# A change to a kernel

A Trainium2 kernel in raw Bass. Each change is traced through the code before it is run; then its result is given, and at the end why.

## The inputs

The reference program's inputs, by name, type and shape:

~~~text
L0_attn_x: float32 [4, 512, 128]
L0_attn_w_qkv: float32 [128, 384]
L0_attn_w_proj: float32 [128, 128]
L0_ffn_Wg: float32 [8, 128, 128]
L0_ffn_Wu: float32 [8, 128, 128]
L0_ffn_Wd: float32 [8, 128, 128]
L0_ffn_Wr: float32 [128, 8]
L0_ffn_temperature: float32 [1]
L1_attn_Wq: float32 [128, 128]
L1_attn_bq: float32 [128]
L1_attn_Wk: float32 [128, 128]
L1_attn_bk: float32 [128]
L1_attn_Wv: float32 [128, 128]
L1_attn_bv: float32 [128]
L1_attn_Wo: float32 [128, 128]
L1_attn_bo: float32 [128]
L1_ffn_router_w: float32 [32, 128]
L1_ffn_router_bias: float32 [32]
L1_ffn_gate_w: float32 [32, 128, 128]
L1_ffn_up_w: float32 [32, 128, 128]
L1_ffn_down_w: float32 [32, 128, 128]
L1_ffn_sgate_w: float32 [512, 128]
L1_ffn_sup_w: float32 [512, 128]
L1_ffn_sdown_w: float32 [128, 512]
~~~

## The kernel

This version passes the check below.

~~~python
import math
from contextlib import ExitStack, contextmanager
import numpy as np
import concourse.bass as bass
from concourse import mybir
F32 = mybir.dt.float32
F32R = mybir.dt.float32r
U32 = mybir.dt.uint32
ALU = mybir.AluOpType
ACT = mybir.ActivationFunctionType
AX = mybir.AxisListType.X
P = 128
class Track:
    def __init__(self, sem, step=1):
        self.sem, self.step = sem, step
        self.base, self.local, self.per_iter, self.i = 0, 0, None, None
    def now(self):
        if self.i is None:
            return self.sem, self.base + self.local
        return self.sem, self.i * self.per_iter + (self.base + self.local)
    def mark(self, instruction):
        instruction.then_inc(self.sem, self.step)
        self.local += self.step
        return self.now()
def need(engine, *values):
    for sem, value in values:
        if sem is not None and not (isinstance(value, int) and value <= 0):
            engine.wait_ge(sem, value)
def skew(n, *stages):
    for t in range(n + len(stages) - 1):
        for k, stage in enumerate(stages):
            if 0 <= t - k < n:
                stage(t - k)
@contextmanager
def loop(nc, count, marks):
    with nc.Fori(0, count) as i:
        for t, n in marks.items():
            t.base, t.local, t.per_iter, t.i = t.base + t.local, 0, n * t.step, i
        yield i
        wrong = {t.sem.name: t.local // t.step for t, n in marks.items() if t.local != n * t.step}
        assert not wrong, f"marks per iteration: {wrong}"
        for t in marks:
            t.base, t.local, t.i = t.base + count * t.per_iter, 0, None
def build(nc, a, out):
    B, S, D = a["x"].shape
    T = B * S
    NT = T // P
    TB = S // P
    GW = 4 * P
    NG = T // GW
    PE, DVE, SCL, POOL, SP = nc.tensor, nc.vector, nc.scalar, nc.gpsimd, nc.sync
    with ExitStack() as ctx:
        tracks = {}
        def sb(name, shape, dt=F32):
            return ctx.enter_context(nc.sbuf_tensor(name, shape, dt))
        def track(name, step=1):
            if name not in tracks:
                tracks[name] = Track(ctx.enter_context(nc.semaphore(name)), step)
            return tracks[name]
        for name in LOOP_TRACKS:
            t = track(name, 16 if "load" in name else 1)
            SP.sem_inc(t.sem, t.step)
            t.local = t.step
        nc.all_engine_barrier()
        bank = [ctx.enter_context(nc.psum_tensor(f"bank{n}", [P, 512], F32)) for n in range(8)]
        x = sb("x", [P, NT, D])
        xn = sb("xn", [P, NT, D])
        xnT = sb("xnT", [P, T])
        ident = sb("ident", [P, P])
        ident2 = sb("ident2", [P, 64])
        headmask = sb("headmask", [P, 16])
        blockones = sb("blockones", [P, P])
        iota_e = sb("iota_e", [P, 32])
        stats = sb("stats", [P, NT, 6])
        mv = sb("mv", [P, NT, 2])
        rstd = sb("rstd", [P, NT])
        s_x = track("x_loaded", 16)
        s_w = track("small_loaded", 16)
        s_c = track("const_pool")
        s_cv = track("const_dve")
        xr = a["x"].rearrange("b (t p) d -> p (b t) d", p=P)
        s_x.mark(SP.dma_start(x[:, :, :], xr))
        def load(name, shape, src):
            t = sb(name, shape)
            s_w.mark(SCL.dma_start(t[:], src))
            return t
        Wr0 = load("Wr0", [D, 8], a["Wr"])
        temp = load("temp", [P, 1], a["temp"].rearrange("(o a) -> o a", o=1).broadcast_to([P, 1]))
        wqkv = load("wqkv", [D, 3 * D], a["wqkv"])
        wproj = load("wproj", [D, D], a["wproj"])
        Wr1 = load("Wr1", [D, 32], a["WrT"])
        rbias = load("rbias", [P, 32], a["rbias"].rearrange("(o a) -> o a", o=1).broadcast_to([P, 32]))
        wq1, wk1, wv1, wo1 = (load(n, [D, D], a[n]) for n in ("Wq", "Wk", "Wv", "Wo"))
        bq1, bk1 = (load(n, [D, 1], a[n].rearrange("(d o) -> d o", o=1)) for n in ("bq", "bk"))
        bv1, bo1 = (load(n, [P, D], a[n].rearrange("(o d) -> o d", o=1).broadcast_to([P, D])) for n in ("bv", "bo"))
        s_c.mark(POOL.memset(ident[:, :], 0.0))
        s_c.mark(POOL.memset(ident2[:, :], 0.0))
        s_c.mark(POOL.memset(headmask[:, :], 1.0))
        s_c.mark(POOL.iota(iota_e[:, :], pattern=[[1, 32]], base=0, channel_multiplier=0,
                           allow_small_or_imprecise_dtypes=True))
        need(POOL, s_c.now())
        s_c.mark(POOL.affine_select(out=ident[:, :], in_=ident[:, :], compare_op=ALU.not_equal, fill=1.0,
                                    base=0, pattern=[[-1, P]], channel_multiplier=1))
        for base in (0, -64):
            s_c.mark(POOL.affine_select(out=ident2[:, :], in_=ident2[:, :], compare_op=ALU.not_equal, fill=1.0,
                                        base=base, pattern=[[-1, 64]], channel_multiplier=1))
            need(POOL, s_c.now())
        s_c.mark(POOL.affine_select(out=headmask[:, :], in_=headmask[:, :], compare_op=ALU.is_ge, fill=0.0,
                                    base=0, pattern=[[-8, 16]], channel_multiplier=1))
        need(POOL, s_c.now())
        s_c.mark(POOL.affine_select(out=headmask[:, :], in_=headmask[:, :], compare_op=ALU.is_ge, fill=0.0,
                                    base=7, pattern=[[8, 16]], channel_multiplier=-1))
        mhalf = sb("mhalf", [P, NT])
        s_c.mark(POOL.memset(mhalf[:, :], -0.5))
        s_cv.mark(DVE.memset(blockones[0:64, 0:64], 1.0))
        s_cv.mark(DVE.memset(blockones[0:64, 64:P], 0.0))
        s_cv.mark(DVE.memset(blockones[64:P, 0:64], 0.0))
        s_cv.mark(DVE.memset(blockones[64:P, 64:P], 1.0))
        need(DVE, s_w.now())
        s_cv.mark(DVE.reciprocal(temp[:, 0:1], temp[:, 0:1]))
        for e in (PE, SCL, DVE):
            need(e, s_c.now(), s_cv.now(), s_w.now(), s_x.now())
        need(POOL, s_cv.now(), s_w.now(), s_x.now())
        s_res = track("x_updated")
        s_ln = {n: track(f"ln_{n}") for n in ("stats", "pow", "norm", "transposed", "evacuated")}
        def layernorm_T(updated, then=lambda g, xT_at: None, banks=(bank[6], bank[7])):
            done, pow_at = [None] * NG, [None] * NG
            def statistics(g):
                ts = range(4 * g, 4 * g + 4)
                need(DVE, updated[g])
                for t in ts:
                    v = s_ln["stats"].mark(DVE.bn_stats(out=stats[:, t, :], in_=x[:, t, :]))
                need(DVE, v)
                for t in ts:
                    v = s_ln["stats"].mark(DVE.bn_aggr(out=mv[:, t, :], in_=stats[:, t, :]))
                need(DVE, v)
                r = rstd[:, 4 * g:4 * g + 4]
                need(POOL, s_ln["stats"].mark(DVE.tensor_scalar(r, mv[:, 4 * g:4 * g + 4, 1], 1e-5, None, ALU.add)))
                pow_at[g] = s_ln["pow"].mark(POOL.tensor_tensor(r, r, mhalf[:, 4 * g:4 * g + 4], ALU.pow))
            def normalise(g):
                need(DVE, pow_at[g])
                if g == 0:
                    need(DVE, s_ln["transposed"].now())
                for t in range(4 * g, 4 * g + 4):
                    v = s_ln["norm"].mark(DVE.tensor_scalar(xn[:, t, :], x[:, t, :], mv[:, t, 0:1], rstd[:, t:t + 1],
                                                            ALU.subtract, ALU.mult))
                b = banks[g % 2]
                need(PE, v, updated[g], done[g - 2] if g > 1 else (None, 0))
                for t in range(4 * g, 4 * g + 4):
                    last = PE.transpose(b[:, t % 4 * P:(t % 4 + 1) * P], xn[:, t, :], ident[:, :])
                need(SCL, s_ln["transposed"].mark(last))
                done[g] = s_ln["evacuated"].mark(SCL.copy(xnT[:, g * GW:(g + 1) * GW], b[:, :]))
            skew(NG, statistics, normalise, lambda g: then(g, done[g]))
            return done
        x_high, x_low = sb("x_high", [P, T], F32R), sb("x_low", [P, T], F32R)
        w_high, w_low = ([sb(f"w_{n}{p}", [P, 2, P], F32R) for p in range(2)] for n in ("high", "low"))
        s_split = track("split")
        s_high = track("x_high_made")
        def split_x(g, xT_at):
            cols = slice(g * GW, (g + 1) * GW)
            need(SCL, xT_at)
            need(POOL, s_high.mark(SCL.copy(x_high[:, cols], xnT[:, cols])))
            return s_split.mark(POOL.tensor_tensor(x_low[:, cols], xnT[:, cols], x_high[:, cols], ALU.subtract))
        wbuf = [sb(f"wbuf{p}", [P, 3, P]) for p in range(2)]
        sg = [sb(f"sg{p}", [P, GW]) for p in range(2)]
        hT = [sb(f"hT{p}", [P, GW]) for p in range(2)]
        wtab = sb("wtab", [P, NT, 32])
        NE = 4
        def expert_loop(E, weights, shared, x_at, logits_read, route, route_steps):
            ld = [track(f"expert_load{p}", 16) for p in range(2)]
            ws = [track(f"expert_split{p}") for p in range(2)]
            gate, up, down = track("expert_gate"), track("expert_up"), track("expert_down")
            silu, hid, acc = track("expert_silu"), track("expert_hidden"), s_res
            psG, psU = bank[0:2], bank[2:4]
            first_row = NE if shared else 0
            def earlier(at, n):
                return at[0], at[1] - n
            def load(row, p):
                need(SP, down.now())
                ld[p].mark(SP.dma_start(wbuf[p][:, :, :], weights[bass.ds(row, 1), :, :, :]
                                        .rearrange("o p k n -> p (o k) n")))
            def split_w(p):
                need(DVE, ld[p].now())
                need(DVE, ws[p].mark(DVE.tensor_copy(w_high[p][:, :, :], wbuf[p][:, 0:2, :])))
                ws[p].mark(DVE.tensor_tensor(w_low[p][:, :, :], wbuf[p][:, 0:2, :], w_high[p][:, :, :], ALU.subtract))
            def product3(ps, p, n, cols):
                PE.matmul(ps, w_high[p][:, n, :], x_high[:, cols], start=True, stop=False)
                PE.matmul(ps, w_high[p][:, n, :], x_low[:, cols], start=False, stop=False)
                return PE.matmul(ps, w_low[p][:, n, :], x_high[:, cols], start=False, stop=True)
            def gate_up(p, g, q, gate_free, up_free, *inputs):
                cols = slice(g * GW, (g + 1) * GW)
                need(PE, gate_free, *inputs)
                gate.mark(product3(psG[q][:, :], p, 0, cols))
                need(PE, up_free)
                up.mark(product3(psU[q][:, :], p, 1, cols))
            def block(i, shared_block=False, first=False, last=False):
                SI, HI, DN, AC = [silu.now()], [hid.now()], [down.now()], [acc.now()]
                pending, ends = None, []
                psO = bank[4:8] if shared_block else bank[4:6]
                def add(m, g, ps, d):
                    need(DVE, d)
                    xg = x[:, 4 * g:4 * g + 4, :]
                    if shared_block:
                        last_add = DVE.scalar_tensor_tensor(out=xg, in0=ps[:, :].rearrange("p (j d) -> p j d", d=D),
                                                            scalar=0.5, in1=xg, op0=ALU.mult, op1=ALU.add)
                    else:
                        for j in range(4):
                            t = 4 * g + j
                            last_add = DVE.scalar_tensor_tensor(
                                out=x[:, t, :], in0=ps[:, j * P:(j + 1) * P], scalar=wtab[:, t, bass.ds(i * NE + m, 1)],
                                in1=x[:, t, :], op0=ALU.mult, op1=ALU.add)
                    AC.append(acc.mark(last_add))
                    ends.append(AC[-1])
                if first:
                    split_w(0)
                    gate_up(0, 0, 0, (None, 0), (None, 0), x_at[0], ws[0].now())
                for s in range(4 * NE):
                    m, g = divmod(s, 4)
                    p, q = m % 2, s % 2
                    G, U = gate.now(), up.now()
                    if first:
                        for _ in range(route_steps[s]):
                            next(route, None)
                    n = s + 1
                    if not (last and n == 4 * NE):
                        inputs = [ws[n // 4 % 2].now()] if n % 4 == 0 else []
                        if first and n < 4:
                            inputs.append(x_at[n])
                        gate_up(n // 4 % 2, n % 4, n % 2, SI[-1], logits_read if first and n == 1 else HI[-1], *inputs)
                    need(SCL, G, HI[-2] if s else earlier(HI[0], 1))
                    SI.append(silu.mark(SCL.activation(sg[q][:, :], psG[q][:, :], ACT.Silu)))
                    need(DVE, SI[-1], U, DN[-2] if s else earlier(DN[0], 1))
                    HI.append(hid.mark(DVE.tensor_tensor(hT[q][:, :], sg[q][:, :], psU[q][:, :], ALU.mult)))
                    ps = psO[g] if shared_block else psO[q]
                    need(PE, HI[-1])
                    if not shared_block:
                        need(PE, AC[s - 1] if s else earlier(AC[0], 1))
                    for j in range(4):
                        flags = (dict(start=m == j == 0, stop=m == j == NE - 1, skip_group_check=True) if shared_block
                                 else dict(start=True, stop=True))
                        last_product = PE.matmul(ps[:, j * P:(j + 1) * P], hT[q][:, j * P:(j + 1) * P], wbuf[p][:, 2, :], **flags)
                    DN.append(down.mark(last_product))
                    if pending:
                        add(*pending)
                    pending = (m, g, ps, DN[-1]) if not shared_block or m == NE - 1 else None
                    if g == 2 and not (last and m == NE - 1):
                        split_w(1 - p)
                    if g == 3 and not (last and m >= NE - 2):
                        load((0 if shared_block else i * NE + first_row) + m + 2, p)
                add(*pending)
                return ends[-NG:]
            load(0, 0)
            load(1, 1)
            if shared:
                block(0, shared_block=True, first=True)
            else:
                block(0, first=True)
            for _ in route:
                pass
            done_blocks = 0 if shared else 1
            blocks = E // NE
            per_block = {gate: 16, up: 16, down: 16, silu: 16, hid: 16, acc: 16, ld[0]: 2, ld[1]: 2, ws[0]: 4, ws[1]: 4}
            if blocks - 1 > done_blocks:
                with loop(nc, blocks - 1 - done_blocks, per_block) as i:
                    block(i)
            return block(blocks - 1, last=True)
        r = {n: sb(f"r_{n}", [P, NT, 32]) for n in ("a", "b", "c", "d")}
        top = sb("top", [P, NT, 8])
        topi = sb("topi", [P, NT, 8], U32)
        topf = sb("topf", [P, NT, 8])
        red = {n: sb(f"red_{n}", [P, NT]) for n in ("a", "b", "c", "d")}
        def chained(tr, engine, instruction):
            v = tr.mark(instruction)
            need(engine, v)
            return v
        def routed_layernorm(W, E, updated):
            x_at, lg = [], []
            def group(g, xT_at):
                need(PE, xT_at, updated[-1])
                for t in range(4 * g, 4 * g + 4):
                    last = PE.matmul(bank[3][:, t * E:(t + 1) * E], xnT[:, t * P:(t + 1) * P], W[:, :], start=True, stop=True)
                lg.append(track("route_logits").mark(last))
                x_at.append(split_x(g, xT_at))
            layernorm_T(updated, group)
            return x_at, lg[-1]
        def bcast(ap2, n):
            return ap2.unsqueeze(2).broadcast_to([P, NT, n])
        ROUTE0 = [24, 100] + [0] * (4 * NE - 2)
        ROUTE1 = [3] * (4 * NE)
        def top_mask(tr, scores, E, k, mask, tmp):
            for t in range(NT):
                v = tr.mark(DVE.max(out=top[:, t, :], in_=scores[:, t, 0:E]))
                if t % 4 == 3:
                    yield
            need(DVE, v)
            for t in range(NT):
                v = tr.mark(DVE.max_index(out=topi[:, t, :], in_max=top[:, t, :], in_values=scores[:, t, 0:E]))
                if t % 4 == 3:
                    yield
            need(DVE, v)
            chained(tr, DVE, DVE.tensor_copy(topf[:, :, :], topi[:, :, :]))
            yield
            io = iota_e[:, 0:E].unsqueeze(1).broadcast_to([P, NT, E])
            for n in range(k):
                dst = mask if n == 0 else tmp
                chained(tr, DVE, DVE.tensor_tensor(dst[:, :, 0:E], io, bcast(topf[:, :, n], E), ALU.is_equal))
                yield
                if n:
                    chained(tr, DVE, DVE.tensor_tensor(mask[:, :, 0:E], mask[:, :, 0:E], tmp[:, :, 0:E], ALU.add))
                    yield
        def ffn0(updated):
            E = 8
            CENTER, LOWER, UPPER = 1.0 / math.e, 0.5 - math.log(4.0 / 3.0), 0.5
            x_at, lg = routed_layernorm(Wr0, E, updated)
            dv, ac = track("route_dve"), track("route_act")
            z, inh, w, fb = (r[n][:, :, 0:E] for n in "abcd")
            ps = bank[3][:, 0:NT * E].rearrange("p (t e) -> p t e", e=E)
            need(DVE, lg)
            c = lambda ins: chained(dv, DVE, ins)
            logits_read = dv.mark(DVE.tensor_scalar(z, ps, temp[:, 0:1], None, ALU.mult))
            need(SCL, logits_read)
            sigmoid_at = ac.mark(SCL.activation(z, z, ACT.Exp, scale=-1.0))
            def route():
                need(DVE, sigmoid_at)
                c(DVE.tensor_scalar(z, z, 1.0, None, ALU.add))
                yield
                c(DVE.reciprocal(inh, z))
                yield
                c(DVE.tensor_scalar(z, inh, CENTER, None, ALU.subtract))
                yield
                c(DVE.tensor_scalar(w, z, -1.0, None, ALU.mult))
                yield
                v = c(DVE.tensor_tensor(z, z, w, ALU.max))
                yield
                need(SCL, v)
                ac.mark(SCL.activation(w, z, ACT.Exp, scale=-10.0))
                v = ac.mark(SCL.activation(fb, z, ACT.Exp, scale=-1.0 / 0.3))
                need(DVE, v)
                c(DVE.tensor_scalar(z, inh, LOWER, None, ALU.is_ge))
                yield
                c(DVE.tensor_tensor(w, w, z, ALU.mult))
                yield
                c(DVE.tensor_scalar(z, inh, UPPER, None, ALU.is_le))
                yield
                c(DVE.tensor_tensor(w, w, z, ALU.mult))
                yield
                c(DVE.tensor_reduce(out=red["a"][:, :], in_=w, axis=AX, op=ALU.add))
                yield
                c(DVE.tensor_scalar(red["a"][:, :], red["a"][:, :], 1e-8, None, ALU.is_lt))
                yield
                c(DVE.tensor_scalar(red["b"][:, :], red["a"][:, :], -1.0, 1.0, ALU.mult, ALU.add))
                yield
                yield from top_mask(dv, r["d"], E, 2, r["a"], r["b"])
                c(DVE.tensor_tensor(fb, fb, z, ALU.mult))
                yield
                c(DVE.tensor_reduce(out=red["c"][:, :], in_=fb, axis=AX, op=ALU.add))
                yield
                c(DVE.tensor_scalar(red["c"][:, :], red["c"][:, :], 1e-8, None, ALU.max))
                yield
                c(DVE.reciprocal(red["c"][:, :], red["c"][:, :]))
                yield
                c(DVE.tensor_tensor(red["c"][:, :], red["c"][:, :], red["a"][:, :], ALU.mult))
                yield
                c(DVE.tensor_tensor(fb, fb, bcast(red["c"][:, :], E), ALU.mult))
                yield
                c(DVE.tensor_tensor(w, w, bcast(red["b"][:, :], E), ALU.mult))
                yield
                c(DVE.tensor_tensor(w, w, fb, ALU.add))
                yield
                c(DVE.tensor_reduce(out=red["c"][:, :], in_=w, axis=AX, op=ALU.add))
                yield
                c(DVE.tensor_scalar(red["c"][:, :], red["c"][:, :], 1e-8, None, ALU.max))
                yield
                c(DVE.reciprocal(red["c"][:, :], red["c"][:, :]))
                yield
                c(DVE.tensor_scalar(red["c"][:, :], red["c"][:, :], 0.5, None, ALU.mult))
                yield
                v = c(DVE.tensor_tensor(wtab[:, :, 0:E], w, bcast(red["c"][:, :], E), ALU.mult))
                yield
            return expert_loop(E, a["ffn0_w"], False, x_at, logits_read, route(), ROUTE0)
        def ffn1(updated):
            E = 32
            x_at, lg = routed_layernorm(Wr1, E, updated)
            dv, ac = track("route_dve"), track("route_act")
            z, w, sc = (r[n][:, :, :] for n in "abd")
            ps = bank[3][:, 0:NT * E].rearrange("p (t e) -> p t e", e=E)
            need(DVE, lg)
            c = lambda ins: chained(dv, DVE, ins)
            logits_read = c(DVE.tensor_tensor(z, ps, rbias[:, :].unsqueeze(1).broadcast_to([P, NT, E]), ALU.add))
            def route():
                c(DVE.tensor_reduce(out=red["a"][:, :], in_=z, axis=AX, op=ALU.max))
                yield
                v = c(DVE.tensor_tensor(z, z, bcast(red["a"][:, :], E), ALU.subtract))
                yield
                need(SCL, v)
                v = ac.mark(SCL.activation(z, z, ACT.Exp))
                need(DVE, v)
                c(DVE.tensor_reduce(out=red["a"][:, :], in_=z, axis=AX, op=ALU.add))
                yield
                c(DVE.reciprocal(red["a"][:, :], red["a"][:, :]))
                yield
                c(DVE.tensor_tensor(sc, z, bcast(red["a"][:, :], E), ALU.mult))
                yield
                yield from top_mask(dv, r["d"], E, 4, r["a"], r["b"])
                c(DVE.tensor_tensor(sc, sc, z, ALU.mult))
                yield
                c(DVE.tensor_reduce(out=red["a"][:, :], in_=sc, axis=AX, op=ALU.add))
                yield
                c(DVE.tensor_scalar(red["a"][:, :], red["a"][:, :], 1e-12, None, ALU.max))
                yield
                c(DVE.reciprocal(red["a"][:, :], red["a"][:, :]))
                yield
                c(DVE.tensor_scalar(red["a"][:, :], red["a"][:, :], 0.5, None, ALU.mult))
                yield
                c(DVE.tensor_tensor(wtab[:, :, 0:E], sc, bcast(red["a"][:, :], E), ALU.mult))
                yield
            return expert_loop(E, a["ffn1_w"], True, x_at, logits_read, route(), ROUTE1)
        H, HD, M = 16, 8, 64
        NK = H // 2
        R = S // M
        qT, kT = sb("qT", [P, T]), sb("kT", [P, T])
        v_sb = sb("v_sb", [P, NT, D])
        klm, qlm = sb("klm", [P, B, M]), sb("qlm", [P, B, M])
        QB, KB = sb("QB", [P, B, H * M]), sb("KB", [P, B, H * M])
        m1 = [sb(f"m1_{p}", [P, NK]) for p in range(2)]
        r1 = sb("r1", [P, NK, 2])
        E3, E3T = sg + [sb("E3_2", [P, GW])], hT
        m3, s3 = sb("m3", [P, B, NK]), sb("s3", [P, B, NK])
        m2, s2, rden = sb("m2", [P, NK]), sb("s2", [P, NK]), sb("rden", [P, B, NK])
        K = [sb(f"K{b}", [P, NK, M]) for b in range(B)]
        KT = sb("KT", [P, NK, M])
        E1 = [sb(f"E1_{p}", [P, H * M]) for p in range(2)]
        E1T = [sb(f"E1T_{p}", [P, NK, P]) for p in range(2)]
        TC = M + HD
        A, Q = ([sb(f"{n}{b}", [P, NK, TC]) for b in range(B)] for n in ("A", "Q"))
        y = [A[b][:, :, M:TC] for b in range(B)]
        A_part = [sb(f"A_part{b}", [P, NK, M]) for b in range(B)]
        y_part = [sb(f"y_part{b}", [P, NK, HD]) for b in range(B)]
        BD = E1T + [e[:, :].rearrange("p (k c) -> p k c", c=P) for e in E1]
        WC = 2 * HD + 2
        WB = sb("WB", [P, B, NK, WC])
        sv = [sb(f"sv{p}", [P, D]) for p in range(2)]
        svT = [sb(f"svT{p}", [P, D]) for p in range(2)]
        HALF = [slice(0, 64), slice(64, P)]
        pe, dv, ac, po = track("attn_pe"), track("attn_dve"), track("attn_act"), track("attn_pool")
        newton = [{n: track(f"newton{b}_{n}") for n in ("pe", "dve", "act")} for b in range(B)]
        def V(ins):
            return chained(dv, DVE, ins)
        def m8(ap2):
            return ap2.unsqueeze(2).broadcast_to([P, NK, M])
        def pv(b):
            return b[:, :].rearrange("p (k m) -> p k m", m=M)
        def pairs(ap2):
            return ap2.unsqueeze(1).broadcast_to([P, NK, M])
        def attn0_constants():
            chained(po, POOL, POOL.memset(WB[:, :, :, :], 0.0))
            need(POOL, po.now())
            chained(po, POOL, POOL.memset(WB[0:64, :, :, 2 * HD:2 * HD + 1], 1.0))
            v = chained(po, POOL, POOL.memset(WB[64:P, :, :, 2 * HD + 1:WC], 1.0))
            for bd in BD:
                v = chained(po, POOL, POOL.memset(bd[:, :, :], 0.0))
            for e in (DVE, SCL, PE):
                need(e, v)
        def attn0(updated):
            xT = layernorm_T(updated)
            for e in (DVE, SCL, PE, POOL):
                need(e, updated[-1])
            q_at, k_at, v_at, QB_at, KB_at, klm_at, proj = ([None] * B for _ in range(7))
            free = {}
            def project(b):
                cols = slice(b * S, (b + 1) * S)
                bq, bk, bv = bank[3 * (b % 2)], bank[3 * (b % 2) + 1], bank[3 * (b % 2) + 2]
                need(PE, xT[b], *free.get(b - 2, ()))
                pq = pe.mark(PE.matmul(bq[:, :], wqkv[:, 0:D], xnT[:, cols], start=True, stop=True))
                pk = pe.mark(PE.matmul(bk[:, :], wqkv[:, D:2 * D], xnT[:, cols], start=True, stop=True))
                for j in range(TB):
                    t = b * TB + j
                    last = PE.matmul(bv[:, j * P:(j + 1) * P], xnT[:, t * P:(t + 1) * P], wqkv[:, 2 * D:3 * D],
                                     start=True, stop=True)
                pvv = pe.mark(last)
                need(SCL, pq)
                q_at[b] = ac.mark(SCL.mul(qT[:, cols], bq[:, :], HD ** -0.5))
                need(DVE, pk)
                k_at[b] = dv.mark(DVE.tensor_copy(kT[:, cols], bk[:, :]))
                need(SCL, pvv)
                v_at[b] = ac.mark(SCL.copy(v_sb[:, b * TB:(b + 1) * TB, :], bv[:, :].rearrange("p (j d) -> p j d", d=D)))
                free[b] = (q_at[b], k_at[b], v_at[b])
            def landmarks(b):
                cols = slice(b * S, (b + 1) * S)
                need(DVE, q_at[b], k_at[b])
                for src, lm in ((qT, qlm), (kT, klm)):
                    dv.mark(DVE.tensor_reduce(out=lm[:, b, :], in_=src[:, cols].rearrange("p (m r) -> p m r", r=R), axis=AX, op=ALU.add))
                need(DVE, dv.now())
                for lm in (qlm, klm):
                    klm_at[b] = dv.mark(DVE.tensor_scalar(lm[:, b, :], lm[:, b, :], 1.0 / R, None, ALU.mult))
                need(DVE, dv.now())
                need(POOL, dv.now())
                hm = headmask[:, :].unsqueeze(2).broadcast_to([P, H, M])
                for eng, tr, lm, dst, at in ((DVE, dv, qlm, QB, QB_at), (POOL, po, klm, KB, KB_at)):
                    at[b] = chained(tr, eng, eng.tensor_tensor(dst[:, b, :].rearrange("p (h m) -> p h m", m=M),
                                                      lm[:, b, :].unsqueeze(1).broadcast_to([P, H, M]), hm, ALU.mult))
            skew(B, project, landmarks)
            Qp = lambda b, k: QB[:, b, k * 2 * M:(k + 1) * 2 * M]
            e3_at, e3T_free, s_free, t_free, sc_at, tr_at, kv_done = {}, {}, {}, {}, {}, {}, {}
            bankK, bank2 = bank[4], bank[5]
            fronts = (q_at[-1], k_at[-1], v_at[-1])
            def scores3(i):
                b, k = divmod(i, NK)
                need(PE, QB_at[b], k_at[b], s_free.get(i - 2, fronts[0]), fronts[1], fronts[2])
                sc_at[i] = pe.mark(PE.matmul(bank[i % 2][:, :], Qp(b, k), kT[:, b * S:(b + 1) * S], start=True, stop=True))
                need(DVE, sc_at[i])
                v = dv.mark(DVE.tensor_reduce(out=m3[:, b, k:k + 1], in_=bank[i % 2][:, :], axis=AX, op=ALU.max, negate=True))
                need(SCL, v, tr_at.get(i - 3, (None, 0)))
                e3_at[i] = s_free[i] = ac.mark(SCL.activation(E3[i % 3][:, :], bank[i % 2][:, :], ACT.Exp,
                                                              bias=m3[:, b, k:k + 1], accum_out=s3[:, b, k:k + 1]))
            def transpose3(i):
                b, k = divmod(i, NK)
                bt = bank[2 + i % 2]
                need(PE, e3_at[i], t_free.get(i - 2, (None, 0)))
                for j in range(TB):
                    last = PE.transpose(bt[:, j * P:(j + 1) * P], E3[i % 3][:, j * P:(j + 1) * P], ident[:, :])
                tr_at[i] = pe.mark(last)
                eng, tr = ((SCL, ac), (DVE, dv))[i % 2]
                need(eng, tr_at[i], kv_done.get(i - 2, (None, 0)))
                cp = SCL.copy(E3T[i % 2][:, :], bt[:, :]) if eng is SCL else DVE.tensor_copy(E3T[i % 2][:, :], bt[:, :])
                t_free[i] = tr.mark(cp)
            def values3(i):
                b, k = divmod(i, NK)
                need(PE, t_free[i])
                for j in range(TB):
                    last = PE.matmul(bankK[:, (b * NK + k) * 16:(b * NK + k + 1) * 16], E3T[i % 2][:, j * P:(j + 1) * P],
                                     v_sb[:, b * TB + j, k * 16:(k + 1) * 16], start=(j == 0), stop=(j == TB - 1))
                kv_done[i] = pe.mark(last)
            k2 = {}
            def kernel2(i):
                b, step = divmod(i, NK)
                kc = K[b]
                if step == 0:
                    need(PE, k2.get("A", fronts[2]), klm_at[b])
                    for k in range(NK):
                        last = PE.matmul(bank2[:, k * M:(k + 1) * M], Qp(b, k), klm[:, b, :], start=True, stop=True)
                    need(DVE, pe.mark(last))
                    V(DVE.tensor_reduce(out=m2[:, :], in_=pv(bank2), axis=AX, op=ALU.max))
                    k2["sub"] = dv.mark(DVE.tensor_tensor(kc[:, :, :], pv(bank2), m8(m2[:, :]), ALU.subtract))
                elif step == 1:
                    need(SCL, k2["sub"])
                    k2["exp"] = ac.mark(SCL.activation(kc[:, :, :], kc[:, :, :], ACT.Exp))
                elif step == 2:
                    need(DVE, k2["exp"])
                    V(DVE.tensor_reduce(out=s2[:, :], in_=kc[:, :, :], axis=AX, op=ALU.add))
                    V(DVE.reciprocal(s2[:, :], s2[:, :]))
                    k2["K"] = dv.mark(DVE.tensor_tensor(kc[:, :, :], kc[:, :, :], m8(s2[:, :]), ALU.mult))
                elif step == 4:
                    need(PE, k2["K"], k2["sub"], k2.get("KT", (None, 0)))
                    k2["sum"] = pe.mark(PE.matmul(bank2[:, :], blockones[:, :], kc[:, :, :], start=True, stop=True))
                    for k in range(NK):
                        for r in HALF:
                            last = PE.matmul(bank[6][r, k * M:(k + 1) * M], kc[r, k, :], ident2[r, :], start=True, stop=True)
                    k2["kt"] = pe.mark(last)
                    need(DVE, k2["sum"])
                    V(DVE.tensor_reduce(out=rden[:, b, :], in_=pv(bank2), axis=AX, op=ALU.max))
                    k2["rden"] = V(DVE.reciprocal(rden[:, b, :], rden[:, b, :]))
                    need(SCL, k2["kt"])
                    k2["KT"] = ac.mark(SCL.copy(KT[:, :, :], pv(bank[6])))
                elif step == 6:
                    need(PE, k2["KT"], k2["rden"])
                    for k in range(NK):
                        for r in HALF:
                            last = PE.matmul(bank2[r, k * M:(k + 1) * M], KT[r, k, :], KT[r, k, :], start=True, stop=True)
                    need(DVE, pe.mark(last))
                    k2["A"] = V(DVE.tensor_tensor(A[b][:, :, 0:M], pv(bank2), m8(rden[:, b, :]), ALU.mult))
                    need(POOL, k2["A"])
                    for h, r in enumerate(HALF):
                        k2["BD"] = po.mark(POOL.tensor_copy(BD[b][r, :, M * h:M * h + M], A[b][r, :, 0:M]))
            skew(B * NK, scores3, lambda i: None, transpose3, values3, kernel2)
            need(DVE, kv_done[B * NK - 1], ac.now())
            V(DVE.reciprocal(s3[:, :, :], s3[:, :, :]))
            kv = bankK[:, :].rearrange("p (g d) -> p g d", d=2 * HD)
            for h, r in enumerate(HALF):
                for b in range(B):
                    y_at = V(DVE.tensor_tensor(A[b][r, :, M:TC], kv[r, b * NK:(b + 1) * NK, HD * h:HD * h + HD],
                                        s3[r, b, :].unsqueeze(2).broadcast_to([64, NK, HD]), ALU.mult))
            need(PE, y_at, k2["BD"])
            need(SCL, y_at, k2["BD"])
            def mat(b, h):
                return bank[b + 4 * h][:, 0:4 * TC].rearrange("p (k c) -> p k c", c=TC)[:, :, 0:M]
            def vec(b, h):
                return bank[b + 4 * h][:, 0:4 * TC].rearrange("p (k c) -> p k c", c=TC)[:, :, M:TC]
            def square(b, X):
                for k in range(NK):
                    c = k % 4 * TC
                    last = PE.matmul(bank[b + 4 * (k // 4)][:, c:c + TC], BD[b][:, k, :], X[:, k, :], start=True, stop=True)
                return newton[b]["pe"].mark(last)
            def times_vectors(b, X):
                for k in range(NK):
                    for r in HALF:
                        c = k % 4 * TC
                        last = PE.matmul(bank[b + 4 * (k // 4)][r, c + M:c + TC], X[r, k, 0:M], X[r, k, M:TC],
                                         start=True, stop=True)
                return newton[b]["pe"].mark(last)
            def block_diagonal(b, X, at):
                need(SCL, at)
                for h, r in enumerate(HALF):
                    last = SCL.copy(BD[b][r, :, M * h:M * h + M], X[r, :, 0:M])
                newton[b]["act"].mark(last)
            def combine(out, in0, scalar, in1, op1):
                return DVE.scalar_tensor_tensor(out=out, in0=in0, scalar=scalar, in1=in1, op0=ALU.mult, op1=op1)
            def newton_step(last_step):
                for b in range(B):
                    need(PE, newton[b]["dve"].now(), newton[b]["act"].now())
                    sq = square(b, A[b])
                    if not last_step:
                        need(SCL, newton[b]["dve"].now())
                        A_part_at = newton[b]["act"].mark(SCL.mul(A_part[b][:, :, :], A[b][:, :, 0:M], 13 / 4))
                    need(DVE, sq)
                    for h in range(2):
                        ks = slice(4 * h, 4 * h + 4)
                        last = combine(Q[b][:, ks, 0:M], A[b][:, ks, 0:M], -3.5, mat(b, h), ALU.add)
                    Q_at = newton[b]["dve"].mark(last)
                    if not last_step:
                        block_diagonal(b, Q[b], Q_at)
                        need(DVE, A_part_at)
                    for h in range(2):
                        ks = slice(4 * h, 4 * h + 4)
                        combine(Q[b][:, ks, M:TC], y[b][:, ks, :], 3.5, vec(b, h), ALU.subtract)
                        last = combine(y_part[b][:, ks, :], y[b][:, ks, :], 13 / 2.75, vec(b, h), ALU.subtract)
                        if not last_step:
                            last = combine(A_part[b][:, ks, :], mat(b, h), -2.75 / 4, A_part[b][:, ks, :], ALU.add)
                    newton[b]["dve"].mark(last)
                for b in range(B):
                    need(PE, newton[b]["dve"].now(), newton[b]["act"].now())
                    need(DVE, times_vectors(b, Q[b]) if last_step else square(b, Q[b]))
                    if not last_step:
                        for h in range(2):
                            ks = slice(4 * h, 4 * h + 4)
                            last = combine(A[b][:, ks, 0:M], mat(b, h), -0.25, A_part[b][:, ks, :], ALU.add)
                        block_diagonal(b, A[b], newton[b]["dve"].mark(last))
                    for h in range(2):
                        ks = slice(4 * h, 4 * h + 4)
                        last = combine(y[b][:, ks, :], y_part[b][:, ks, :], 2.75, vec(b, h), ALU.add)
                    need(DVE, newton[b]["dve"].mark(last))
            for n in range(6):
                newton_step(n == 5)
            for b in range(B):
                need(PE, newton[b]["dve"].now())
                for k in range(NK):
                    for r in HALF:
                        last = PE.matmul(bank[b][r, k * HD:(k + 1) * HD], K[b][r, k, :], A[b][r, k, M:TC], start=True, stop=True)
                need(DVE, pe.mark(last))
                for h, r in enumerate(HALF):
                    WB_at = dv.mark(DVE.scalar_tensor_tensor(
                        out=WB[r, b, :, HD * h:HD * h + HD], in0=bank[b][r, 0:NK * HD].rearrange("p (k d) -> p k d", d=HD),
                        scalar=0.25 ** 6, in1=rden[r, b, :].unsqueeze(2).broadcast_to([64, NK, HD]), op0=ALU.mult, op1=ALU.mult))
            need(PE, dv.now(), *(n["dve"].now() for n in newton))
            e1_at, h_free, c_done, t1_free, sv_done, sv_free, svT_done, svT_ev, pr_done = ({} for _ in range(9))
            def scores1(t):
                b, j = divmod(t, TB)
                need(PE, KB_at[b], q_at[b])
                for h in range(2):
                    i = 2 * t + h
                    need(PE, h_free.get(i - 3, (None, 0)))
                    at = pe.mark(PE.matmul(bank[i % 3][:, :], qT[:, t * P:(t + 1) * P], KB[:, b, h * 512:(h + 1) * 512], start=True, stop=True))
                    need(DVE, at, c_done.get(t - 2, (None, 0)))
                    V(DVE.tensor_reduce(out=m1[h][:, :], in_=pv(bank[i % 3]), axis=AX, op=ALU.max))
                    h_free[i] = dv.mark(DVE.tensor_tensor(E1[t % 2][:, h * 512:(h + 1) * 512].rearrange("p (k m) -> p k m", m=M),
                                                          pv(bank[i % 3]), m8(m1[h][:, :]), ALU.subtract))
                    need(SCL, h_free[i])
                    e1_at[t] = ac.mark(SCL.activation(E1[t % 2][:, h * 512:(h + 1) * 512], E1[t % 2][:, h * 512:(h + 1) * 512], ACT.Exp))
            def transpose1(t):
                need(PE, e1_at[t])
                for h in range(2):
                    need(PE, t1_free.get((t - 1, h), (None, 0)))
                    for k in range(4):
                        last = PE.transpose(bank[3 + h][:, k * P:(k + 1) * P], E1[t % 2][:, (4 * h + k) * P:(4 * h + k + 1) * P], ident[:, :])
                    c_done[t] = pe.mark(last)
                    need(SCL, c_done[t], sv_done.get(t - 2, (None, 0)))
                    t1_free[t, h] = ac.mark(SCL.copy(E1T[t % 2][:, 4 * h:4 * h + 4, :], bank[3 + h][:, :].rearrange("p (k t) -> p k t", t=P)))
            def values1(t):
                b = t // TB
                need(PE, t1_free[t, 1], sv_free.get(t - 1, (None, 0)))
                for k in range(NK):
                    last = PE.matmul(bank[5][:, k * WC:(k + 1) * WC], E1T[t % 2][:, k, :], WB[:, b, k, :], start=True, stop=True)
                sv_done[t] = pe.mark(last)
                o = bank[5][:, 0:NK * WC].rearrange("p (k c) -> p k c", c=WC)
                need(DVE, sv_done[t], svT_done.get(t - 2, (None, 0)))
                V(DVE.reciprocal(r1[:, :, :], o[:, :, 2 * HD:WC]))
                sv_free[t] = dv.mark(DVE.tensor_tensor(sv[t % 2][:, :].rearrange("p (k h d) -> p k h d", h=2, d=HD),
                                                       o[:, :, 0:2 * HD].rearrange("p k (h d) -> p k h d", d=HD),
                                                       r1[:, :, :].unsqueeze(3).broadcast_to([P, NK, 2, HD]), ALU.mult))
            def transpose_sv(t):
                need(PE, sv_free[t], svT_ev.get(t - 1, (None, 0)))
                svT_done[t] = pe.mark(PE.transpose(bank[6][:, 0:P], sv[t % 2][:, :], ident[:, :]))
                need(SCL, svT_done[t], pr_done.get(t - 2, (None, 0)))
                svT_ev[t] = ac.mark(SCL.copy(svT[t % 2][:, :], bank[6][:, 0:P]))
            res = {}
            def output(t):
                need(PE, svT_ev[t], res.get(t - 1, (None, 0)))
                pr_done[t] = pe.mark(PE.matmul(bank[7][:, 0:D], svT[t % 2][:, :], wproj[:, :], start=True, stop=True))
                need(DVE, pr_done[t])
                res[t] = s_res.mark(DVE.tensor_tensor(x[:, t, :], bank[7][:, 0:D], x[:, t, :], ALU.add))
            skew(NT, scores1, transpose1, values1, transpose_sv, output)
            return [res[TB * b + TB - 1] for b in range(B)]
        NW = 2 * S // P - 1
        Ew = [sb(f"Ew{p}", [P, P]) for p in range(3)]
        EwT = [sb(f"EwT{p}", [P, P]) for p in range(2)]
        mw, sw = sb("mw", [P, B * NW]), sb("sw", [P, B * NW])
        bqs = sb("bqs", [P, 1])
        oT = [sb(f"oT{p}", [P, S]) for p in range(2)]
        ORDER = [w for w in range(0, NW, 2)] + [w for w in range(1, NW, 2)]
        def attn1(updated):
            SC = 1.0 / math.sqrt(8.0)
            xT = layernorm_T(updated)
            for e in (DVE, SCL, PE, POOL):
                need(e, updated[-1])
            vw = QB
            V(DVE.tensor_scalar(bqs[:, :], bq1[:, :], SC, None, ALU.mult))
            need(SCL, dv.now())
            q_at, k_at, v_at = ([None] * B for _ in range(3))
            def project(b):
                cols = slice(b * S, (b + 1) * S)
                need(PE, xT[b])
                if b:
                    need(PE, q_at[b - 1], k_at[b - 1])
                pq = pe.mark(PE.matmul(bank[0][:, :], wq1[:, :], xnT[:, cols], start=True, stop=True))
                pk = pe.mark(PE.matmul(bank[1][:, :], wk1[:, :], xnT[:, cols], start=True, stop=True))
                need(SCL, pq)
                q_at[b] = ac.mark(SCL.activation(qT[:, cols], bank[0][:, :], ACT.Identity, bias=bqs[:, 0:1], scale=SC))
                need(SCL, pk)
                k_at[b] = ac.mark(SCL.activation(kT[:, cols], bank[1][:, :], ACT.Identity, bias=bk1[:, 0:1]))
                for g, n in ((0, 4), (1, NW - 4)):
                    bk = bank[2 + 2 * (b % 2) + g]
                    if b > 1:
                        need(PE, v_at[b - 2])
                    for w in range(n):
                        c = b * S + (4 * g + w) * 64
                        last = PE.matmul(bk[:, w * P:(w + 1) * P], xnT[:, c:c + P], wv1[:, :], start=True, stop=True)
                    need(DVE, pe.mark(last))
                    v_at[b] = dv.mark(DVE.tensor_tensor(vw[:, b, 4 * g * D:(4 * g + n) * D].rearrange("p (w d) -> p w d", d=D),
                                                        bk[:, 0:n * P].rearrange("p (w d) -> p w d", d=D),
                                                        bv1[:, :].unsqueeze(1).broadcast_to([P, n, D]), ALU.add))
            for b in range(B):
                project(b)
            need(PE, dv.now(), ac.now())
            s_at, n_at, t_at, c_at, o_at, res = ({} for _ in range(6))
            def scores(i):
                b, n = divmod(i, NW)
                w = ORDER[n]
                win = slice(b * S + w * 64, b * S + w * 64 + P)
                bs, e = bank[i % 2], Ew[i % 3]
                need(PE, s_at.get(i - 2, (None, 0)))
                need(DVE, pe.mark(PE.matmul(bs[:, 0:P], qT[:, win], kT[:, win], start=True, stop=True)))
                v = dv.mark(DVE.tensor_reduce(out=mw[:, i:i + 1], in_=bs[:, 0:P], axis=AX, op=ALU.max, negate=True))
                need(SCL, v, t_at.get(i - 3, (None, 0)))
                s_at[i] = ac.mark(SCL.activation(e[:, :], bs[:, 0:P], ACT.Exp, bias=mw[:, i:i + 1], accum_out=sw[:, i:i + 1]))
            def normalise(i):
                e = Ew[i % 3]
                need(DVE, s_at[i])
                V(DVE.reciprocal(sw[:, i:i + 1], sw[:, i:i + 1]))
                n_at[i] = dv.mark(DVE.tensor_scalar(e[:, :], e[:, :], sw[:, i:i + 1], None, ALU.mult))
            def transposed(i):
                need(PE, n_at[i], c_at.get(i - 2, (None, 0)))
                t_at[i] = pe.mark(PE.transpose(bank[2 + i % 2][:, 0:P], Ew[i % 3][:, :], ident[:, :]))
                need(SCL, t_at[i], o_at.get(i - 2, (None, 0)))
                c_at[i] = ac.mark(SCL.copy(EwT[i % 2][:, :], bank[2 + i % 2][:, 0:P]))
            ev = {}
            def values(i):
                b, n = divmod(i, NW)
                w = ORDER[n]
                bo = bank[4 + b % 2]
                need(PE, c_at[i], ev.get(b - 2, (None, 0)))
                o_at[i] = pe.mark(PE.matmul(bo[:, w * 64:w * 64 + P], vw[:, b, w * D:(w + 1) * D], EwT[i % 2][:, :],
                                            start=(n == 0), stop=(n == NW - 1), skip_group_check=True))
                if n == NW - 1:
                    need(SCL, o_at[i], res.get(b - 2, (None, 0)))
                    o = oT[b % 2]
                    SCL.copy(o[:, 0:64], bo[:, 0:64])
                    SCL.mul(o[:, 64:S - 64], bo[:, 64:S - 64], 0.5)
                    ev[b] = ac.mark(SCL.copy(o[:, S - 64:S], bo[:, S - 64:S]))
            def output(i):
                b, n = divmod(i, NW)
                if n != NW - 1:
                    return
                bo = bank[6 + b % 2]
                need(PE, ev[b], res.get(b - 2, (None, 0)))
                for j in range(TB):
                    last = PE.matmul(bo[:, j * P:(j + 1) * P], oT[b % 2][:, j * P:(j + 1) * P], wo1[:, :], start=True, stop=True)
                need(DVE, pe.mark(last))
                xs = x[:, b * TB:(b + 1) * TB, :]
                V(DVE.tensor_tensor(xs, bo[:, :].rearrange("p (j d) -> p j d", d=D), xs, ALU.add))
                res[b] = s_res.mark(DVE.tensor_tensor(xs, xs, bo1[:, :].unsqueeze(1).broadcast_to([P, TB, D]), ALU.add))
            skew(B * NW, scores, normalise, transposed, values, output)
            return [res[b] for b in range(B)]
        attn0_constants()
        up = [s_x.now()] * NG
        up = ffn0(up)
        up = attn0(up)
        up = ffn0(up)
        up = ffn1(up)
        up = attn1(up)
        up = ffn1(up)
        s_out = track("stored", 16)
        need(SP, s_res.now())
        s_out.mark(SP.dma_start(out.rearrange("b (t p) d -> p (b t) d", p=P), x[:, :, :]))
        need(SP, s_out.now())
LOOP_TRACKS = ("expert_load0 expert_load1 expert_gate expert_up expert_down expert_split0 expert_split1 expert_silu expert_hidden "
               "x_updated").split()
_X = "x wqkv wproj Wr temp WrT rbias Wq Wk Wv Wo bq bk bv bo ffn0_w ffn1_w".split()
def kernel(**inputs):
    import numpy as _np
    import concourse.bacc as _bacc
    from concourse import mybir as _mybir
    from concourse.bass_utils import run_bass_kernel_spmd as _run
    i = {k: _np.asarray(v) for k, v in inputs.items()}
    t = lambda w: w.transpose(0, 2, 1)
    rows = lambda w: w.reshape(4, P, w.shape[1])
    g0, u0, d0 = (i[f"L0_ffn_{n}"] for n in ("Wg", "Wu", "Wd"))
    g1 = _np.concatenate([t(rows(i["L1_ffn_sgate_w"])), t(i["L1_ffn_gate_w"])])
    u1 = _np.concatenate([t(rows(i["L1_ffn_sup_w"])), t(i["L1_ffn_up_w"])])
    d1 = _np.concatenate([i["L1_ffn_sdown_w"].T.reshape(4, P, P), t(i["L1_ffn_down_w"])])
    a = {
        "x": i["L0_attn_x"], "wqkv": i["L0_attn_w_qkv"], "wproj": i["L0_attn_w_proj"],
        "Wr": i["L0_ffn_Wr"], "temp": i["L0_ffn_temperature"],
        "WrT": i["L1_ffn_router_w"].T, "rbias": i["L1_ffn_router_bias"],
        "Wq": i["L1_attn_Wq"], "Wk": i["L1_attn_Wk"], "Wv": i["L1_attn_Wv"], "Wo": i["L1_attn_Wo"],
        "bq": i["L1_attn_bq"], "bk": i["L1_attn_bk"], "bv": i["L1_attn_bv"], "bo": i["L1_attn_bo"],
        "ffn0_w": _np.stack([g0, u0, d0], axis=2),
        "ffn1_w": _np.stack([g1, u1, d1], axis=2),
    }
    nc = _bacc.Bacc("TRN2", target_bir_lowering=False, num_devices=1)
    arrays, aps = {}, {}
    for name in _X:
        v = _np.ascontiguousarray(a[name])
        arrays[f"in_{name}"] = v
        aps[name] = nc.dram_tensor(f"in_{name}", v.shape, _mybir.dt.from_np(v.dtype), kind="ExternalInput").ap()
    out = nc.dram_tensor("out", a["x"].shape, _mybir.dt.float32, kind="ExternalOutput").ap()
    build(nc, aps, out)
    return _run(nc, [arrays], core_ids=[0]).results[0]["out"]
~~~

## The check

Each version is built for the chip and then run in the instruction-level simulator with its race detector on. The run must end, and the outputs must be finite and agree with the reference within bounds. A version can fail by a data race, a semaphore race, a deadlock, NaN or inf, wrong values, a read of memory that it has not written, or a refusal by the build. The simulator fills memory that was never written with NaN and refuses most reads of bytes that still belong to an earlier tile.

## Change 1, to the kernel above

~~~diff
--- before.py
+++ after.py
@@ -572,16 +572,20 @@
                     need(POOL, k2["A"])
                     for h, r in enumerate(HALF):
                         k2["BD"] = po.mark(POOL.tensor_copy(BD[b][r, :, M * h:M * h + M], A[b][r, :, 0:M]))
-            skew(B * NK, scores3, lambda i: None, transpose3, values3, kernel2)
-            need(DVE, kv_done[B * NK - 1], ac.now())
-            V(DVE.reciprocal(s3[:, :, :], s3[:, :, :]))
-            kv = bankK[:, :].rearrange("p (g d) -> p g d", d=2 * HD)
-            for h, r in enumerate(HALF):
-                for b in range(B):
-                    y_at = V(DVE.tensor_tensor(A[b][r, :, M:TC], kv[r, b * NK:(b + 1) * NK, HD * h:HD * h + HD],
-                                        s3[r, b, :].unsqueeze(2).broadcast_to([64, NK, HD]), ALU.mult))
-            need(PE, y_at, k2["BD"])
-            need(SCL, y_at, k2["BD"])
+            y_at, kv = {}, bankK[:, :].rearrange("p (g d) -> p g d", d=2 * HD)
+            def normalise3(i):
+                b, k = divmod(i, NK)
+                if k != NK - 1:
+                    return
+                need(DVE, kv_done[i], e3_at[i])
+                V(DVE.reciprocal(s3[:, b, :], s3[:, b, :]))
+                for h, r in enumerate(HALF):
+                    y_at[b] = dv.mark(DVE.tensor_tensor(A[b][r, :, M:TC], kv[r, b * NK:(b + 1) * NK, HD * h:HD * h + HD],
+                                                        s3[r, b, :].unsqueeze(2).broadcast_to([64, NK, HD]), ALU.mult))
+            skew(B * NK, scores3, kernel2, transpose3, values3, normalise3)
+            need(SCL, y_at[B - 1], k2["BD"])
+            need(DVE, y_at[B - 1])
+            TURNS = [1, 2, 0, 3]
             def mat(b, h):
                 return bank[b + 4 * h][:, 0:4 * TC].rearrange("p (k c) -> p k c", c=TC)[:, :, 0:M]
             def vec(b, h):
@@ -605,9 +609,11 @@
                 newton[b]["act"].mark(last)
             def combine(out, in0, scalar, in1, op1):
                 return DVE.scalar_tensor_tensor(out=out, in0=in0, scalar=scalar, in1=in1, op0=ALU.mult, op1=op1)
-            def newton_step(last_step):
-                for b in range(B):
+            def newton_step(first_step, last_step):
+                for b in TURNS:
                     need(PE, newton[b]["dve"].now(), newton[b]["act"].now())
+                    if first_step:
+                        need(PE, y_at[b] if b else y_at[B - 1], k2["BD"])
                     sq = square(b, A[b])
                     if not last_step:
                         need(SCL, newton[b]["dve"].now())
@@ -627,7 +633,7 @@
                         if not last_step:
                             last = combine(A_part[b][:, ks, :], mat(b, h), -2.75 / 4, A_part[b][:, ks, :], ALU.add)
                     newton[b]["dve"].mark(last)
-                for b in range(B):
+                for b in TURNS:
                     need(PE, newton[b]["dve"].now(), newton[b]["act"].now())
                     need(DVE, times_vectors(b, Q[b]) if last_step else square(b, Q[b]))
                     if not last_step:
@@ -640,7 +646,7 @@
                         last = combine(y[b][:, ks, :], y_part[b][:, ks, :], 2.75, vec(b, h), ALU.add)
                     need(DVE, newton[b]["dve"].mark(last))
             for n in range(6):
-                newton_step(n == 5)
+                newton_step(n == 0, n == 5)
             for b in range(B):
                 need(PE, newton[b]["dve"].now())
                 for k in range(NK):
@@ -790,9 +796,9 @@
                 res[b] = s_res.mark(DVE.tensor_tensor(xs, xs, bo1[:, :].unsqueeze(1).broadcast_to([P, TB, D]), ALU.add))
             skew(B * NW, scores, normalise, transposed, values, output)
             return [res[b] for b in range(B)]
-        attn0_constants()
         up = [s_x.now()] * NG
         up = ffn0(up)
+        attn0_constants()
         up = attn0(up)
         up = ffn0(up)
         up = ffn1(up)
~~~

### Trace

1. The hunks in order.
 - Front end of attn0: the `lambda i: None` stage is gone. `kernel2` moves from skew stage 4 to stage 1 (banks 5 and 6, `K`, `KT`, `A`, `BD`, semaphores attn_pe/dve/act/pool). A new stage `normalise3` reads `kv`, a view of bank 4, and writes `s3` and the last 8 columns of `A[b]`, once per batch. The single PE wait on `y_at` and `k2["BD"]` disappears. SCL keeps its wait, and DVE gains `need(DVE, y_at[B - 1])`.
 - `newton_step` gains `first_step`, the order `TURNS = [1, 2, 0, 3]`, and a PE wait per batch.
 - The second loop takes the same order, and the call passes `n == 0`.
 - `attn0_constants()` moves behind the first `ffn0`.

2. Sizes. `xT[b]` comes from a list of NG groups, and `project` uses one group per batch, so S = 512. TURNS and the four entries of `BD` give B = 4. Then T = 2048, NT = 16, TB = 4, NK = 8, and the skew runs over 32 items.

3. Moved constants: does anything use `WB`, `E1` or `E1T` before the memsets? ffn0 uses `sg`, `hT`, `wbuf`, `x_high` and the `r` tiles, none of them in `BD`. `E3` is built from `sg` plus its own tile. The first readers of `BD` and `WB` are in attn0, and `for e in (DVE, SCL, PE): need(e, v)` still precedes it. POOL's own copies into `BD` follow its chained memsets. Only POOL marks `attn_pool`. This closes.

4. `kernel2` one trip after `scores3`. At trip t it runs item t-1. Step 0 of batch 0 runs at t = 1. PE reads `Qp(b, k)` from `QB` while its listed waits, `k2.get("A", fronts[2])` and `klm_at[b]`, do not name `QB_at`. Is `QB` complete? PE already passed `need(PE, QB_at[b], ...)` in `scores3(8b)`, issued one trip earlier. Closed on the PE queue.

5. Bank 5 under `kernel2`. For batch 0 the wait is `fronts[2]`, the last SCL evacuation of V, which also covers batch 1's earlier use of bank 5. For later batches it is `k2["A"]`. Inside a batch, step 4 waits on `k2["K"]` and `k2["sub"]`, and step 6 on `k2["rden"]`, so PE never writes bank 5 beside a DVE read. In bank 6 the layer norm evacuations precede `xT`, and later batches wait on `k2["KT"]`. `KT` itself is rewritten after `k2["kt"]`, a PE mark behind the previous batch's readers. Every wait names a mark made earlier in program order, so no cycle appears.

6. `normalise3` data. `need(DVE, kv_done[i], e3_at[i])` at i = 8b+7 covers all eight products of batch b and all its accumulated sums in `s3[:, b, :]`. SCL writes only other columns of `s3` afterwards. The reciprocal is chained by `V`. The output columns M:TC are disjoint from 0:M, which step 6 writes and POOL reads. Operands are one PSUM and one SBUF input on DVE, in the same partitions. The values are right.

7. `normalise3` bank. `kv` is bank 4 for all batches: batch b holds columns 128b to 128b+127. The old code read it only after `kv_done[B * NK - 1]`, when PE had finished with the bank. Now `normalise3(7)` runs at t = 11. At that trip `values3(8)` is issued just before it, and at t = 12 `values3(9)` follows. Both do `PE.matmul(bankK[:, ...` into bank 4. Is any of them ordered against the DVE read of columns 0 to 127?

8. Waits on the two sides. `values3(8)` waits on `t_free[8]`, an SCL copy. The DVE read waits on `kv_done[7]` and `e3_at[7]`, not on `kv_done[8]`. On DVE, the preceding copy of `transpose3(9)` waits on `tr_at[9]`, but PE issues `values3(8)` after that transpose, so this gives no order.

9. `values3(9)` waits on `t_free[9]`, the mark of that DVE copy, which sits immediately before `normalise3(7)` on DVE. So the event releasing the PE matmuls also lets DVE go on to its reciprocal and then to the two reads of bank 4. PE has `scores3(13)` and `transpose3(11)` first, and neither waits on `y_at[0]`. `kernel2(11)` is step 3, which issues nothing. No later wait on PE before newton names `y_at`.

10. Do disjoint columns save it? The Trainium skill's PSUM page says that a TensorE write and a VectorE read of one bank in the same 32-partition quadrant collide even at disjoint columns, that the hardware does not arbitrate, and that reads can return wrong data. The matmuls write all 128 partitions; each DVE read takes 64 of them. The quadrants overlap. The same pattern recurs at i = 15 (against `values3(16)`, `values3(17)`) and i = 23. At i = 31 no PE write to bank 4 follows before newton, so that trip is clean.

11. Newton entry, order 1, 2, 0, 3. Batch b writes banks b and b+4.
 - Batch 1 writes banks 1 and 5. The last SCL read of bank 1 is the exp of item 31, which PE awaited in `transpose3(31)`. Bank 5 was last read for `k2["A"]`, implied by `k2["BD"]`.
 - Batch 2 writes banks 2 and 6. `t_free[30]` was awaited by `values3(30)`, and `k2["KT"]` by step 6.
 - Batch 0 writes banks 0 and 4. The guard `y_at[b] if b else y_at[B - 1]` holds PE until all `kv` reads end.
 - Batch 3 writes banks 3 and 7, covered by `t_free[31]` and the old layer norm.
 - Each `A[b]` has its y columns by its own `y_at`, or a later one. `k2["BD"]` covers all POOL copies.

12. The SCL side waits on `y_at[3]` and `k2["BD"]` before `A_part` and the `BD` writes. DVE waits on its own `y_at[3]` before reading y. TURNS permutes independent batches, with separate semaphores per batch, and both loops use the same order. The output stage still waits on each batch's final mark. Nothing fails here.

13. Weighing. Data values, deadlock, semaphores and the moved memsets close. The newton guard protects bank 4 once the front end is over, but inside the front end three of the four `normalise3` calls read bank 4 while PE may write the next batch's products there. Only timing could separate them: the four matmuls are short and the DVE read comes after a small reciprocal. The forecast is an unordered TensorE write and VectorE read of bank 4, first at `normalise3(7)`, reported as a PSUM bank conflict. The doubt is that the bytes are disjoint, so a purely byte-based check, or a favourable schedule, would let it through.

Verdict before the run: it fails with a data race (chance of passing: 33 in 100).

### Result

The version failed with a data race.

~~~text
PsumBankConflict: PSUM bank conflict (core 0): DVE READ(bank4) and the earlier PE WRITE(bank4) both use PSUM bank 4, partitions 0-31, and nothing orders them: the earlier instruction is PE instruction #538 and engine DVE is only synchronized with PE instructions through #525.
Prior Instruction I-1891 :  PE Matmult out=[dt.float32@bank4_set+144:[[512, 128], [1, 16]]] in=[dt.float32@v_sb_set+912:[[2048, 128], [1, 16]], dt.float32@hT1_set+384:[[512, 128], [1, 128]]] start_tensor_calc=False stop_tensor_calc=True tile_size=(128, 128) tile_position=(0, 0)  update:S[attn_pe]++1
Current Instruction I-1865 : DVE TensorTensor wait:S[attn_dve]>=55 out=[dt.float32@A0_set+64:[[576, 64], [72, 8], [1, 8]]] in=[dt.float32@bank4_set:[[512, 64], [16, 8], [1, 8]], dt.float32@s3_set:[[32, 64], [1, 8], [0, 8]]] op=AluOpType.mult  update:S[attn_dve]++1
~~~

## Trying a fix

Steps 7 to 10 found it. The write at bank4+144 is `values3(9)` (9 * 16 columns), whose last product is PE #538; the DVE read of bank 4 that writes `A0_set+64` is `normalise3(7)`, ordered only after PE #525. A repair must keep PE writes out of the bank being read: alternate two banks and wait before each reuse.

~~~diff
--- before.py
+++ after.py
@@ -503,5 +503,5 @@
             Qp = lambda b, k: QB[:, b, k * 2 * M:(k + 1) * 2 * M]
             e3_at, e3T_free, s_free, t_free, sc_at, tr_at, kv_done = {}, {}, {}, {}, {}, {}, {}
-            bankK, bank2 = bank[4], bank[5]
+            bankK, bank2 = (bank[4], bank[7]), bank[5]
             fronts = (q_at[-1], k_at[-1], v_at[-1])
             def scores3(i):
@@ -527,7 +527,7 @@
             def values3(i):
                 b, k = divmod(i, NK)
-                need(PE, t_free[i])
+                need(PE, t_free[i], y_at.get(b - 2, (None, 0)))
                 for j in range(TB):
-                    last = PE.matmul(bankK[:, (b * NK + k) * 16:(b * NK + k + 1) * 16], E3T[i % 2][:, j * P:(j + 1) * P],
+                    last = PE.matmul(bankK[b % 2][:, (b * NK + k) * 16:(b * NK + k + 1) * 16], E3T[i % 2][:, j * P:(j + 1) * P],
                                      v_sb[:, b * TB + j, k * 16:(k + 1) * 16], start=(j == 0), stop=(j == TB - 1))
                 kv_done[i] = pe.mark(last)
@@ -573,5 +573,5 @@
                     for h, r in enumerate(HALF):
                         k2["BD"] = po.mark(POOL.tensor_copy(BD[b][r, :, M * h:M * h + M], A[b][r, :, 0:M]))
-            y_at, kv = {}, bankK[:, :].rearrange("p (g d) -> p g d", d=2 * HD)
+            y_at, kv = {}, [bk[:, :].rearrange("p (g d) -> p g d", d=2 * HD) for bk in bankK]
             def normalise3(i):
                 b, k = divmod(i, NK)
@@ -581,5 +581,5 @@
                 V(DVE.reciprocal(s3[:, b, :], s3[:, b, :]))
                 for h, r in enumerate(HALF):
-                    y_at[b] = dv.mark(DVE.tensor_tensor(A[b][r, :, M:TC], kv[r, b * NK:(b + 1) * NK, HD * h:HD * h + HD],
+                    y_at[b] = dv.mark(DVE.tensor_tensor(A[b][r, :, M:TC], kv[b % 2][r, b * NK:(b + 1) * NK, HD * h:HD * h + HD],
                                                         s3[r, b, :].unsqueeze(2).broadcast_to([64, NK, HD]), ALU.mult))
             skew(B * NK, scores3, kernel2, transpose3, values3, normalise3)
~~~

Batch b + 1 now writes the other bank while DVE reads batch b, and PE waits for `y_at[b - 2]` before a bank is reused. That mark is made eight trips before its first wait, so no cycle arises. Bank 7 is idle after the layer norm, whose evacuation PE awaits through `xT`. At Newton entry batch 3 writes bank 7 behind `y_at[3]`, and batch 0 writes bank 4 behind the same mark. The remaining risk is a fault that the conflict hid. Chance of passing: 91 in 100.

The patched version passed the check.

The run confirms that alternating banks 4 and 7 clears the conflict in the simulator; the patched version was not run on a chip. The patch cures the fault and keeps `normalise3` inside the pipeline. It gives up bank 7 in the front end and adds a wait on `y_at[b - 2]` for batches 2 and 3. No run tested the bank change without that wait. By the code the wait adds no order: `values3(11)` and `values3(19)` already wait on `t_free[11]` and `t_free[19]`, marks that DVE makes after `y_at[0]` and `y_at[1]`, and PE issues them before `values3(16)` and `values3(24)`.

## Why change 1 failed

The deciding rule is the Trainium skill's PSUM page: two engines must not use one bank and quadrant together, even at disjoint columns. In the passing kernel `need(DVE, kv_done[B * NK - 1], ac.now())` held the reads until PE had left the bank. On a chip the overlap would be harmful by that page: an error notification and mostly wrong data in colliding reads (not run).

The trace in hindsight. The forecast was right. Steps 7 to 10 decided it.

Step 9 is false in "PE has `scores3(13)` and `transpose3(11)` first". `values3(9)` runs at t = 12, so the instructions ahead of it in that trip are those of `scores3(12)` and `transpose3(10)`. Neither waits on `y_at[0]`, so the conclusion holds.

The doubt in step 13, that a byte-based check might let disjoint columns through, is settled: the checker reports by bank and partitions. The recurrence at i = 15 and i = 23 follows from the code, but the run stopped at the first conflict. In the patched version the bank split covers those trips too.

To carry over. When an evacuation of a PSUM bank is moved from after a pipeline into it, check that each matrix engine write to that bank, in a quadrant that the read covers, is ordered before or after the read, even where the columns are disjoint.
